# LoRA B split moved on-chip per tile, with reworked prologue loads and step order

A Trainium2 kernel in raw Bass, reviewed for correctness before it was run.

## The reference

~~~python
import numpy as np
import jax
import jax.numpy as jnp
def _softmax(x, axis=-1):
    return jax.nn.softmax(x, axis=axis)
def _gelu(x):
    return jax.nn.gelu(x, approximate=True)
def _silu(x):
    return jax.nn.silu(x)
def _sigmoid(x):
    return jax.nn.sigmoid(x)
def _layernorm(x, axis=-1, eps=1e-05):
    m = jnp.mean(x, axis=axis, keepdims=True)
    v = jnp.var(x, axis=axis, keepdims=True)
    return (x - m) / jnp.sqrt(v + eps)
def _scatter_add(tgt, idx, src, axis=0):
    return tgt.at[idx].add(src)
def _segment_sum(src, seg, n):
    return jax.ops.segment_sum(src, seg, n)
kernel_name = 'mk_cond_resid_d2_seqx_r8_666c73'
def setup_inputs(seed: int=0):
    np.random.seed(seed)
    _w = jnp.asarray
    def _rec_inputs():
        import jax
        import jax.numpy as jnp
        _rk = jax.random.key(seed)
        x = -7.109e-05 + 0.9999 * jax.random.normal(jax.random.fold_in(_rk, 1), (128, 32, 512), jnp.float32)
        _lenS = 32 - jax.random.randint(jax.random.fold_in(_rk, 7), (128,), 0, max(1, 32 // 4) + 1, jnp.int32)
        _lenS2 = 32 - jax.random.randint(jax.random.fold_in(_rk, 8), (128,), 0, max(1, 32 // 4) + 1, jnp.int32)
        itok_B_0_31 = jax.random.randint(jax.random.fold_in(_rk, 11), (128,), 0, 32, jnp.int32)
        itok_B_0_23 = jax.random.randint(jax.random.fold_in(_rk, 12), (128,), 0, 24, jnp.int32)
        return (x, itok_B_0_31, itok_B_0_23)
    x, itok_B_0_31, itok_B_0_23 = _rec_inputs()
    def _L0_cond_setup():
        import jax, jax.numpy as jnp
        import numpy as np
        S, C, D = (32, 32, 32)
        B, T = (64, 512)
        key = jax.random.key(seed)
        k_x, k_w, k_s = jax.random.split(key, 3)
        x = jax.random.normal(k_x, (B, C, T), dtype=jnp.float32)
        subjects = jax.random.randint(k_s, (B,), 0, S, dtype=jnp.int64)
        std = float(np.sqrt(2.0 / (C + D)))
        weights = jax.random.normal(k_w, (S, C, D), dtype=jnp.float32) * std * (1.0 / np.sqrt(C))
        biases = jnp.zeros((S, 1, D), dtype=jnp.float32)
        return {'x': x, 'subjects': subjects, 'weights': weights, 'biases': biases}
    _L0_cond_all = _L0_cond_setup()
    _L0_cond_in = {k: v for k, v in _L0_cond_all.items() if k in ('weights', 'biases')}
    del _L0_cond_all
    def _L1_cond_setup():
        import jax, jax.numpy as jnp
        import numpy as np
        R = 16
        ALPHA = 32
        SCALING = ALPHA / R
        SLOTS = 32
        IN_F = 512
        OUT_F = 512
        B, T = (8, 128)
        key = jax.random.key(seed)
        k1, k2, k3, k4, k5, k6 = jax.random.split(key, 6)
        x = jax.random.normal(k1, (B, T, IN_F), dtype=jnp.float32)
        adapter_mapping = jax.random.randint(k2, (B,), 0, SLOTS, dtype=jnp.int32)
        W = jax.random.normal(k3, (OUT_F, IN_F), dtype=jnp.float32) * 0.02
        b = jax.random.normal(k4, (OUT_F,), dtype=jnp.float32) * 0.02
        lora_As = jax.random.normal(k5, (SLOTS, IN_F, R), dtype=jnp.float32) * 0.02
        lora_Bs = jax.random.normal(k6, (SLOTS, R, OUT_F), dtype=jnp.float32) * 0.02
        return {'x': x, 'adapter_mapping': adapter_mapping, 'W': W, 'b': b, 'lora_As': lora_As, 'lora_Bs': lora_Bs}
    _L1_cond_all = _L1_cond_setup()
    _L1_cond_in = {k: v for k, v in _L1_cond_all.items() if k in ('W', 'b', 'lora_As', 'lora_Bs')}
    del _L1_cond_all
    return {'x': x, 'itok_B_0_31': itok_B_0_31, 'itok_B_0_23': itok_B_0_23, 'L0_cond_weights': _L0_cond_in['weights'], 'L0_cond_biases': _L0_cond_in['biases'], 'L1_cond_W': _L1_cond_in['W'], 'L1_cond_b': _L1_cond_in['b'], 'L1_cond_lora_As': _L1_cond_in['lora_As'], 'L1_cond_lora_Bs': _L1_cond_in['lora_Bs']}
def reference(x, itok_B_0_31, itok_B_0_23, L0_cond_weights, L0_cond_biases, L1_cond_W, L1_cond_b, L1_cond_lora_As, L1_cond_lora_Bs):
    import jax
    import jax.numpy as jnp
    def _L0_cond_ref(x, subjects, weights, biases):
        import jax, jax.numpy as jnp
        import numpy as np
        S, C, D = (32, 32, 32)
        B, T = (64, 512)
        w = weights[subjects]
        b = biases[subjects]
        out = jnp.einsum('bct,bcd->bdt', x, w)
        return out + jnp.transpose(b, (0, 2, 1))
    def _L1_cond_ref(x, adapter_mapping, W, b, lora_As, lora_Bs):
        import jax, jax.numpy as jnp
        import numpy as np
        R = 16
        ALPHA = 32
        SCALING = ALPHA / R
        SLOTS = 32
        IN_F = 512
        OUT_F = 512
        B, T = (8, 128)
        base_out = jnp.einsum('bti,oi->bto', x, W) + b
        A = lora_As[adapter_mapping]
        Bm = lora_Bs[adapter_mapping]
        lora_h = jnp.einsum('bti,bir->btr', x, A)
        lora_out = jnp.einsum('btr,bro->bto', lora_h, Bm)
        return base_out + lora_out * SCALING
    x = x + _L0_cond_ref(x, itok_B_0_31, L0_cond_weights, L0_cond_biases)
    x = x + _L1_cond_ref(x, itok_B_0_23, L1_cond_W, L1_cond_b, L1_cond_lora_As, L1_cond_lora_Bs)
    return x
_drawn_inputs = setup_inputs
def setup_inputs(seed=0):
    import zlib
    import numpy as np
    out = dict(_drawn_inputs(seed))
    spreads = {'L0_cond_biases': (0.0, 0.1)}
    factors = {'L1_cond_b': 3.384}
    for name, (base, spread) in spreads.items():
        noise = np.random.default_rng([zlib.crc32(name.encode()), seed]).standard_normal(out[name].shape)
        drawn = base * np.exp(spread * noise) if base else spread * noise
        out[name] = jnp.asarray(drawn.astype(out[name].dtype))
    for name, factor in factors.items():
        out[name] = (out[name] * factor).astype(out[name].dtype)
    return out
~~~

## The kernel before

This version passed the check below.

~~~python
from contextlib import ExitStack
import concourse.bass as bass
from concourse import mybir
BATCH, ROWS, FEAT = 128, 32, 512
SLOTS, RANK = 32, 16
P = 128
PER_TILE = P // ROWS
TILES = BATCH // PER_TILE
CHUNKS = FEAT // P
HALF = FEAT // 2
HCOLS = PER_TILE * RANK
SCALING = 2.0
WROW = 2 * (HALF + HCOLS)
def build(nc, x, subj, slot, w0, b0, w1, b1, lora_a, lora_b, out):
    fp32 = mybir.dt.float32
    f32r = mybir.dt.float32r
    i32 = mybir.dt.int32
    ALU = mybir.AluOpType
    AX = mybir.AxisListType
    ACT = mybir.ActivationFunctionType
    x_t = x.rearrange("(n b) c f -> n (b c) f", b=PER_TILE)
    out_t = out.rearrange("(n b) c f -> n (b c) f", b=PER_TILE)
    b_split = nc.dram_tensor("b_split", (2, SLOTS, RANK, FEAT), fp32, kind="Internal").ap()
    def tile_of(tiles, t):
        return tiles[t] if isinstance(t, int) else tiles[bass.ds(t, 1)].rearrange("a p f -> (a p) f")
    ctx = ExitStack()
    with ctx:
        def sb(name, shape, dt=fp32):
            return ctx.enter_context(nc.sbuf_tensor(name, shape, dt))
        def ps(name, shape):
            return ctx.enter_context(nc.psum_tensor(name, shape, fp32))
        def sem(name):
            return ctx.enter_context(nc.semaphore(name))
        index = sb("index", [1, 2, BATCH], i32)
        subj_row = sb("subj_row", [SLOTS, BATCH], i32)
        subj_f = sb("subj_f", [SLOTS, BATCH])
        number = sb("number", [SLOTS, 1], i32)
        number_f = sb("number_f", [SLOTS, 1])
        one_hot = sb("one_hot", [SLOTS, BATCH])
        b0_rows = sb("b0_rows", [SLOTS, P])
        bias0 = sb("bias0", [P, TILES])
        ident = sb("ident", [P, P])
        eye_rows = sb("eye_rows", [P, ROWS])
        h_mask = sb("h_mask", [P, P])
        w_nat = sb("w_nat", [P, CHUNKS, FEAT])
        w_sum = sb("w_sum", [P, CHUNKS, FEAT])
        w_cat = sb("w_cat", [P, 2, CHUNKS, WROW], f32r)
        bias1 = sb("bias1", [P, FEAT])
        s_raw = sb("s_raw", [P, SLOTS, ROWS])
        s_sum = sb("s_sum", [P, SLOTS, ROWS])
        s_all = sb("s_all", [P, SLOTS, 2, ROWS], f32r)
        a_raw = sb("a_raw", [P, SLOTS, CHUNKS * RANK])
        a_all = sb("a_all", [P, SLOTS, 2, CHUNKS * RANK], f32r)
        b_raw = sb("b_raw", [P, SLOTS * RANK // P, FEAT])
        b_all = sb("b_all", [P, 2, SLOTS * RANK // P, FEAT], f32r)
        x_raw = [sb(f"x_raw{u}", [P, FEAT]) for u in range(2)]
        x_hi = [sb(f"x_hi{u}", [P, FEAT], f32r) for u in range(2)]
        x_lo = [sb(f"x_lo{u}", [P, FEAT], f32r) for u in range(2)]
        w_blk = [sb(f"w_blk{u}", [P, 2, P], f32r) for u in range(2)]
        b_t = [sb(f"b_t{u}", [P, FEAT], f32r) for u in range(2)]
        x2 = sb("x2", [P, FEAT])
        x2t_hi = [sb(f"x2t_hi{u}", [P, CHUNKS, P], f32r) for u in range(2)]
        x2t_lo = [sb(f"x2t_lo{u}", [P, CHUNKS, P], f32r) for u in range(2)]
        h_m = sb("h_m", [P, P])
        ht_hi = sb("ht_hi", [P, P], f32r)
        ht_lo = sb("ht_lo", [P, P], f32r)
        out_sb = [sb(f"out_sb{u}", [P, FEAT]) for u in range(2)]
        x2_ps = ps("x2_ps", [P, FEAT])
        x2t_ps = ps("x2t_ps", [P, CHUNKS, P])
        ht_ps = ps("ht_ps", [P, P])
        out_ps = [ps(f"out_ps{u}", [P, 2, FEAT]) for u in range(2)]
        wt_ps = [out_ps[0][:, 0, :], out_ps[0][:, 1, :], out_ps[1][:, 0, :], out_ps[1][:, 1, :]]
        a_at = [HALF, 2 * HALF + HCOLS]
        second = [slice(HALF, 2 * HALF + HCOLS), slice(HALF + HCOLS, WROW)]
        h_at = [0, HALF]
        o_at = [HCOLS, 0]
        index_in, subj_in, b0_in, b1_in, s_in, a_in, b_in = (sem(n) for n in (
            "index_in", "subj_in", "b0_in", "b1_in", "s_in", "a_in", "b_in"))
        w_in = [sem(f"w_in{c}") for c in range(CHUNKS)]
        x_in = [sem(f"x_in{u}") for u in range(2)]
        b_got = [sem(f"b_got{u}") for u in range(2)]
        stored = [sem(f"stored{u}") for u in range(2)]
        consts, blanks, masks, blocks_zeroed = sem("consts"), sem("blanks"), sem("masks"), sem("blocks_zeroed")
        as_float, one_hot_done, b0_spread, bias0_raw, bias0_done = (sem(n) for n in (
            "as_float", "one_hot_done", "b0_spread", "bias0_raw", "bias0_done"))
        wt_done, w_summed, w_hi_done, w_lo_done = (sem(n) for n in (
            "wt_done", "w_summed", "w_hi_done", "w_lo_done"))
        s_summed, s_hi_done, s_lo_done = sem("s_summed"), sem("s_hi_done"), sem("s_lo_done")
        a_hi_done, a_lo_done = sem("a_hi_done"), sem("a_lo_done")
        b_hi_done, b_lo_done, b_saved = sem("b_hi_done"), sem("b_lo_done"), sem("b_saved")
        x_hi_done, x_lo_done = sem("x_hi_done"), sem("x_lo_done")
        blk_done, a_done = sem("blk_done"), sem("a_done")
        x2_done, x2_moved, x2t_done, x2t_hi_done, x2t_lo_done = (sem(n) for n in (
            "x2_done", "x2_moved", "x2t_done", "x2t_hi_done", "x2t_lo_done"))
        h_done, h_masked, ht_done, ht_hi_done, ht_lo_done = (sem(n) for n in (
            "h_done", "h_masked", "ht_done", "ht_hi_done", "ht_lo_done"))
        out_done = sem("out_done")
        out_moved = [sem(f"out_moved{u}") for u in range(2)]
        def in_pairs(eng, step):
            pairs = TILES // 2
            for u in range(2):
                step(u, u, 0, TILES)
            with eng.Fori(1, pairs - 3) as pair:
                for u in range(2):
                    step(2 * pair + u, u, pair, TILES)
            for pair in range(pairs - 3, pairs):
                for u in range(2):
                    t = 2 * pair + u
                    step(t, u, pair, TILES - 1 - t)
        def is_first(pair):
            return isinstance(pair, int) and pair == 0
        def four_of(which, t, engine):
            return nc.values_load_multi_w_load_instructions(
                index[0:1, which, bass.ds(t * PER_TILE, PER_TILE)], engines=[engine],
                min_val=0, max_val=SLOTS - 1,
                skip_runtime_bounds_check_because="indices name one of the SLOTS")[1]
        def w_block(part, c):
            at = P * c + (HCOLS if c >= CHUNKS // 2 else 0)
            return w_cat[:, part, :, at:at + P]
        def w_sum_block(c):
            return w_sum[:, :, P * c:P * (c + 1)]
        block = ctx.enter_context(nc.Block())
        @block.sync
        def _(sp):
            sp.dma_start(index[:, 0, :], subj.rearrange("(a n) -> a n", a=1)).then_inc(index_in, 16)
            for j in range(PER_TILE):
                sp.dma_start(s_raw[ROWS * j:ROWS * (j + 1)], w0.rearrange("s c d -> c s d")).then_inc(s_in, 16)
            sp.dma_start(a_raw[:], lora_a.rearrange("s (p k) r -> p s (k r)", k=CHUNKS)).then_inc(a_in, 16)
            sp.dma_start(index[:, 1, :], slot.rearrange("(a n) -> a n", a=1)).then_inc(index_in, 16)
            sp.dma_start(b_raw[:], lora_b.rearrange("(g s) r o -> (s r) g o", g=SLOTS * RANK // P)).then_inc(b_in, 16)
            sp.dma_start(bias1[:], b1.rearrange("(a n) -> a n", a=1).to_broadcast([P, FEAT])).then_inc(b1_in, 16)
            def load_x(t, u):
                if not isinstance(t, int) or t >= 2:
                    sp.wait_ge(x_hi_done, t - 1)
                    sp.wait_ge(x_lo_done, t - 1)
                sp.dma_start(x_raw[u][:], tile_of(x_t, t)).then_inc(x_in[u], 16)
            def take_b(t, u):
                slots = four_of(1, t, mybir.EngineType.SP)
                for j in range(PER_TILE):
                    sp.dma_start(b_t[u][32 * j:32 * j + 32, :].bitcast(fp32),
                                 b_split[:, bass.ds(slots[j], 1), :, :].rearrange("h a r o -> (h a) r o")).then_inc(b_got[u], 16)
            for t in range(2, 5):
                load_x(t, t % 2)
            rows = b_split.rearrange("h (g s) r o -> h (s r) g o", g=SLOTS * RANK // P)
            sp.wait_ge(b_hi_done, 1)
            sp.dma_start(rows[0], b_all[:, 0, :, :].bitcast(fp32)).then_inc(b_saved, 16)
            sp.wait_ge(b_lo_done, 1)
            sp.dma_start(rows[1], b_all[:, 1, :, :].bitcast(fp32)).then_inc(b_saved, 16)
            sp.wait_ge(index_in, 32)
            sp.wait_ge(b_saved, 32)
            for u in range(2):
                take_b(u, u)
            def step(t, u, pair, left):
                if left >= 5:
                    load_x(t + 5, 1 - u)
                if left >= 2:
                    sp.wait_ge(out_done, t + 1)
                    take_b(t + 2, u)
                sp.wait_ge(out_moved[u], pair + 1)
                sp.dma_start(tile_of(out_t, t), out_sb[u][:]).then_inc(stored[u], 16)
            in_pairs(sp, step)
            for u in range(2):
                sp.wait_ge(stored[u], 16 * (TILES // 2))
        @block.gpsimd
        def _(pool):
            pool.memset(ident[:], 0.0).then_inc(blanks, 1)
            pool.wait_ge(blanks, 1)
            pool.affine_select(out=ident[:], in_=ident[:], compare_op=ALU.not_equal, fill=1.0, base=0,
                               pattern=[[-1, P]], channel_multiplier=1).then_inc(consts, 1)
            pool.iota(number[:], pattern=[[0, 1]], base=0, channel_multiplier=1).then_inc(consts, 1)
            pool.memset(w_sum[:], 0.0).then_inc(blanks, 1)
            pool.wait_ge(blanks, 2)
            pool.affine_select(out=w_sum[:], in_=w_sum[:], compare_op=ALU.not_equal, fill=1.0, base=0,
                               pattern=[[1, CHUNKS], [-1, FEAT]], channel_multiplier=CHUNKS).then_inc(consts, 1)
            def lo_of_x(t, u):
                pool.wait_ge(x_hi_done, t + 1)
                pool.tensor_tensor(x_lo[u][:], x_raw[u][:], x_hi[u][:].bitcast(fp32), ALU.subtract).then_inc(x_lo_done, 1)
            def place_a(t, u):
                slots = four_of(1, t, mybir.EngineType.Pool)
                for j in range(PER_TILE):
                    at = a_at[u] + RANK * j
                    last = pool.tensor_copy(
                        w_cat[:, :, :, at:at + RANK],
                        a_all[:, bass.ds(slots[j], 1), :, :].rearrange("p a h (k r) -> p (a h) k r", k=CHUNKS))
                last.then_inc(a_done, 1)
            lo_of_x(0, 0)
            lo_of_x(1, 1)
            lo_of_x(2, 0)
            pool.wait_ge(index_in, 32)
            pool.wait_ge(a_hi_done, 1)
            pool.wait_ge(a_lo_done, 1)
            for u in range(2):
                place_a(u, u)
            def step(t, u, pair, left):
                if left >= 3:
                    lo_of_x(t + 3, 1 - u)
                if left >= 2:
                    pool.wait_ge(h_done, t + 1)
                    place_a(t + 2, u)
            in_pairs(pool, step)
        @block.scalar
        def _(act):
            for u in range(2):
                act.dma_start(x_raw[u][:], x_t[u]).then_inc(x_in[u], 16)
                if u == 0:
                    act.dma_start(subj_row[:], subj.rearrange("(a n) -> a n", a=1).to_broadcast([SLOTS, BATCH])).then_inc(subj_in, 16)
                    act.dma_start(b0_rows[:, 0:ROWS], b0.rearrange("s a d -> s (a d)")).then_inc(b0_in, 16)
            for c in range(CHUNKS):
                act.dma_start(w_nat[:, c, :], w1[P * c:P * (c + 1), :]).then_inc(w_in[c], 16)
            def hi_of_x(t, u, pair):
                act.wait_ge(x_in[u], 16 * pair + 16)
                act.copy(x_hi[u][:], x_raw[u][:]).then_inc(x_hi_done, 1)
            def place_w(t, u):
                subjects = four_of(0, t, mybir.EngineType.Activation)
                for j in range(PER_TILE):
                    rows = slice(ROWS * j, ROWS * (j + 1))
                    last = act.copy(w_blk[u][rows, :, rows],
                                    s_all[rows, bass.ds(subjects[j], 1), :, :].rearrange("p a h d -> p (a h) d"))
                last.then_inc(blk_done, 1)
            def move_x2(t, u):
                act.wait_ge(x2_done, t + 1)
                if not isinstance(t, int) or t >= 1:
                    act.wait_ge(x2t_done, t)
                bias = bias0[:, t:t + 1] if isinstance(t, int) else bias0[:, bass.ds(t, 1)]
                act.activation(x2[:], x2_ps[:], ACT.Identity, bias=bias).then_inc(x2_moved, 1)
            def hi_of_x2t(t, u):
                act.wait_ge(x2t_done, t + 1)
                act.copy(x2t_hi[u][:], x2t_ps[:]).then_inc(x2t_hi_done, 1)
            hi_of_x(0, 0, 0)
            act.wait_ge(s_summed, 1)
            act.copy(s_all[:, :, 0, :], s_sum[:]).then_inc(s_hi_done, 1)
            hi_of_x(1, 1, 0)
            act.wait_ge(blocks_zeroed, 1)
            act.wait_ge(index_in, 32)
            act.wait_ge(s_hi_done, 1)
            act.wait_ge(s_lo_done, 1)
            for u in range(2):
                place_w(u, u)
            act.wait_ge(b0_in, 16)
            for j in range(1, PER_TILE):
                last = act.copy(b0_rows[:, ROWS * j:ROWS * (j + 1)], b0_rows[:, 0:ROWS])
            last.then_inc(b0_spread, 1)
            act.wait_ge(a_in, 16)
            act.copy(a_all[:, :, 0, :], a_raw[:]).then_inc(a_hi_done, 1)
            act.wait_ge(bias0_done, 1)
            move_x2(0, 0)
            hi_of_x(2, 0, 1)
            place_w(2, 0)
            for c in range(CHUNKS):
                act.wait_ge(w_summed, c + 1)
                act.copy(w_block(0, c), w_sum_block(c)).then_inc(w_hi_done, 1)
            hi_of_x2t(0, 0)
            move_x2(1, 1)
            act.wait_ge(b_in, 16)
            act.copy(b_all[:, 0, :, :], b_raw[:]).then_inc(b_hi_done, 1)
            def step(t, u, pair, left):
                if left >= 1:
                    hi_of_x2t(t + 1, 1 - u)
                if left >= 2:
                    move_x2(t + 2, u)
                act.wait_ge(ht_done, t + 1)
                act.copy(ht_hi[:], ht_ps[:]).then_inc(ht_hi_done, 1)
                if left >= 3:
                    hi_of_x(t + 3, 1 - u, pair + 1 + u)
                    place_w(t + 3, 1 - u)
            in_pairs(act, step)
        @block.vector
        def _(dve):
            for u in range(2):
                last = dve.memset(w_blk[u][:].bitcast(fp32), 0.0)
            last.then_inc(blocks_zeroed, 1)
            dve.memset(h_mask[:], 0.0).then_inc(masks, 1)
            dve.wait_ge(masks, 1)
            for j in range(PER_TILE):
                rows = slice(ROWS * j, ROWS * (j + 1))
                last = dve.memset(h_mask[rows, rows], SCALING)
            last.then_inc(masks, 1)
            dve.wait_ge(consts, 1)
            dve.reduce_sum(eye_rows[:], ident[:].rearrange("p (j d) -> p d j", j=PER_TILE), axis=AX.X).then_inc(masks, 1)
            dve.wait_ge(masks, 3)
            dve.wait_ge(s_in, 16 * PER_TILE)
            dve.tensor_tensor(s_sum[:], s_raw[:],
                              eye_rows[:].rearrange("p (a d) -> p a d", a=1).to_broadcast([P, SLOTS, ROWS]),
                              ALU.add).then_inc(s_summed, 1)
            dve.wait_ge(s_hi_done, 1)
            dve.tensor_tensor(s_all[:, :, 1, :], s_sum[:], s_all[:, :, 0, :].bitcast(fp32), ALU.subtract).then_inc(s_lo_done, 1)
            dve.wait_ge(subj_in, 16)
            dve.tensor_copy(subj_f[:], subj_row[:]).then_inc(as_float, 1)
            dve.wait_ge(consts, 2)
            dve.tensor_copy(number_f[:], number[:]).then_inc(as_float, 1)
            dve.wait_ge(as_float, 2)
            dve.tensor_scalar(one_hot[:], subj_f[:], number_f[:, 0:1], None, ALU.is_equal).then_inc(one_hot_done, 1)
            dve.wait_ge(bias0_raw, 1)
            for j in range(PER_TILE):
                rows = slice(ROWS * j, ROWS * (j + 1))
                last = dve.tensor_copy(bias0[rows, :], x2t_ps[rows, 0, :].rearrange("p (t j) -> p j t", j=PER_TILE)[:, j, :])
            last.then_inc(bias0_done, 1)
            def lo_of_a():
                dve.wait_ge(a_hi_done, 1)
                dve.tensor_tensor(a_all[:, :, 1, :], a_raw[:], a_all[:, :, 0, :].bitcast(fp32), ALU.subtract).then_inc(a_lo_done, 1)
            lo_of_a()
            dve.wait_ge(consts, 3)
            for c in range(CHUNKS):
                dve.wait_ge(wt_done, c + 1)
                dve.tensor_tensor(w_sum_block(c), wt_ps[c].rearrange("p (k o) -> p k o", k=CHUNKS), w_sum_block(c),
                                  ALU.add).then_inc(w_summed, 1)
            for c in range(CHUNKS):
                dve.wait_ge(w_hi_done, c + 1)
                dve.tensor_tensor(w_block(1, c), w_sum_block(c), w_block(0, c).bitcast(fp32),
                                  ALU.subtract).then_inc(w_lo_done, 1)
            def lo_of_x2t(t, u):
                dve.wait_ge(x2t_hi_done, t + 1)
                dve.tensor_tensor(x2t_lo[u][:], x2t_ps[:], x2t_hi[u][:].bitcast(fp32), ALU.subtract).then_inc(x2t_lo_done, 1)
            lo_of_x2t(0, 0)
            dve.wait_ge(b_hi_done, 1)
            dve.tensor_tensor(b_all[:, 1, :, :], b_raw[:], b_all[:, 0, :, :].bitcast(fp32), ALU.subtract).then_inc(b_lo_done, 1)
            dve.wait_ge(b1_in, 16)
            def step(t, u, pair, left):
                dve.wait_ge(h_done, t + 1)
                h = out_ps[u][:, 1, h_at[u]:h_at[u] + HCOLS].rearrange("p (j a r) -> p j a r", j=PER_TILE, a=1)
                dve.tensor_tensor(h_m[:].rearrange("p (j a r) -> p j a r", j=PER_TILE, a=2),
                                  h.to_broadcast([P, PER_TILE, 2, RANK]),
                                  h_mask[:].rearrange("p (j a r) -> p j a r", j=PER_TILE, a=2),
                                  ALU.mult).then_inc(h_masked, 1)
                if left >= 1:
                    lo_of_x2t(t + 1, 1 - u)
                dve.wait_ge(ht_hi_done, t + 1)
                dve.tensor_tensor(ht_lo[:], ht_ps[:], ht_hi[:].bitcast(fp32), ALU.subtract).then_inc(ht_lo_done, 1)
                dve.wait_ge(out_done, t + 1)
                if not is_first(pair):
                    dve.wait_ge(stored[u], 16 * pair)
                dve.tensor_tensor(out_sb[u][:, 0:HALF], out_ps[u][:, 0, 0:HALF], bias1[:, 0:HALF], ALU.add)
                dve.tensor_tensor(out_sb[u][:, HALF:], out_ps[u][:, 1, o_at[u]:o_at[u] + HALF],
                                  bias1[:, HALF:], ALU.add).then_inc(out_moved[u], 1)
            in_pairs(dve, step)
        @block.tensor
        def _(pe):
            def part(out_, left, right, start=False, stop=False):
                return pe.matmul(out_, left, right, start=start, stop=stop, skip_group_check=True)
            def to_x2(t, u):
                pe.wait_ge(blk_done, t + 1)
                if not isinstance(t, int) or t >= 1:
                    pe.wait_ge(x2_moved, t)
                pe.wait_ge(x_hi_done, t + 1)
                part(x2_ps[:], w_blk[u][:, 0, :], x_hi[u][:], start=True)
                part(x2_ps[:], w_blk[u][:, 1, :], x_hi[u][:])
                pe.wait_ge(x_lo_done, t + 1)
                part(x2_ps[:], w_blk[u][:, 0, :], x_lo[u][:], stop=True).then_inc(x2_done, 1)
            def turn_x2(t):
                pe.wait_ge(x2_moved, t + 1)
                for k in range(CHUNKS):
                    last = pe.transpose(x2t_ps[:, k, :], x2[:].rearrange("p (f k) -> p k f", k=CHUNKS)[:, k, :], ident[:])
                last.then_inc(x2t_done, 1)
            pe.wait_ge(one_hot_done, 1)
            pe.wait_ge(b0_spread, 1)
            pe.matmul(x2t_ps[:, 0, :], b0_rows[:], one_hot[:], start=True, stop=True).then_inc(bias0_raw, 1)
            to_x2(0, 0)
            for c in range(CHUNKS):
                pe.wait_ge(w_in[c], 16)
                for k in range(CHUNKS):
                    last = pe.transpose(wt_ps[c][:, P * k:P * (k + 1)],
                                        w_nat[:, c, :].rearrange("p (f k) -> p k f", k=CHUNKS)[:, k, :], ident[:])
                last.then_inc(wt_done, 1)
            turn_x2(0)
            to_x2(1, 1)
            pe.wait_ge(w_lo_done, CHUNKS)
            def step(t, u, pair, left):
                first_out, second_out = out_ps[u][:, 0, 0:HALF], out_ps[u][:, 1, 0:HALF + HCOLS]
                pe.wait_ge(x2t_hi_done, t + 1)
                pe.wait_ge(a_done, t + 1)
                if not is_first(pair):
                    pe.wait_ge(out_moved[u], pair)
                for k in range(CHUNKS):
                    part(second_out, x2t_hi[u][:, k, :], w_cat[:, 0, k, second[u]], start=(k == 0))
                    part(second_out, x2t_hi[u][:, k, :], w_cat[:, 1, k, second[u]])
                pe.wait_ge(x2t_lo_done, t + 1)
                for k in range(CHUNKS):
                    last = part(second_out, x2t_lo[u][:, k, :], w_cat[:, 0, k, second[u]])
                last.then_inc(h_done, 1)
                if left >= 1:
                    turn_x2(t + 1)
                if left >= 2:
                    to_x2(t + 2, u)
                for k in range(CHUNKS):
                    part(first_out, x2t_hi[u][:, k, :], w_cat[:, 0, k, 0:HALF], start=(k == 0))
                    part(first_out, x2t_hi[u][:, k, :], w_cat[:, 1, k, 0:HALF])
                pe.wait_ge(h_masked, t + 1)
                pe.transpose(ht_ps[:], h_m[:], ident[:]).then_inc(ht_done, 1)
                for k in range(CHUNKS):
                    part(first_out, x2t_lo[u][:, k, :], w_cat[:, 0, k, 0:HALF])
                halves = [(first_out, b_t[u][:, 0:HALF]),
                          (out_ps[u][:, 1, o_at[u]:o_at[u] + HALF], b_t[u][:, HALF:])]
                pe.wait_ge(b_got[u], 16 * PER_TILE * (pair + 1))
                pe.wait_ge(ht_hi_done, t + 1)
                for o, b in halves:
                    part(o, ht_hi[:], b)
                pe.wait_ge(ht_lo_done, t + 1)
                for o, b in halves:
                    last = part(o, ht_lo[:], b, stop=True)
                last.then_inc(out_done, 1)
            in_pairs(pe, step)
    return nc
_INS = ['x', 'itok_B_0_31', 'itok_B_0_23', 'L0_cond_weights', 'L0_cond_biases', 'L1_cond_W', 'L1_cond_b',
        'L1_cond_lora_As', 'L1_cond_lora_Bs']
def kernel(**inputs):
    import numpy as np
    import concourse.bacc as bacc
    from concourse.bass_utils import run_bass_kernel_spmd
    nc = bacc.Bacc("TRN2", target_bir_lowering=False, num_devices=1)
    arrays, args = {}, []
    for name in _INS:
        a = np.ascontiguousarray(inputs[name])
        arrays[f"in_{name}"] = a
        args.append(nc.dram_tensor(f"in_{name}", a.shape, mybir.dt.from_np(a.dtype), kind="ExternalInput").ap())
    out = nc.dram_tensor("out", (BATCH, ROWS, FEAT), mybir.dt.float32, kind="ExternalOutput").ap()
    build(nc, *args, out)
    result = run_bass_kernel_spmd(nc, [arrays], core_ids=[0])
    return result.results[0]["out"]
~~~

## The change

The change drops the DRAM round trip that stored high and low parts of `lora_b`. Each tile now loads its four raw B slots twice into 32-row groups; ScalarE multiplies by a row mask into `b_mid`, and VectorE subtracts to leave the high part in the upper 16 rows and the low part in the lower 16. The A load is halved so its split starts earlier, the W loads move to the SP queue, and a tiny ScalarE copy brings the first activation early. The h transpose moves ahead of the next x2 matmuls so that its high and low parts are ready sooner.

~~~diff
--- before.py
+++ after.py
@@ -19,9 +19,8 @@
     AX = mybir.AxisListType
     ACT = mybir.ActivationFunctionType
     x_t = x.rearrange("(n b) c f -> n (b c) f", b=PER_TILE)
     out_t = out.rearrange("(n b) c f -> n (b c) f", b=PER_TILE)
-    b_split = nc.dram_tensor("b_split", (2, SLOTS, RANK, FEAT), fp32, kind="Internal").ap()
     def tile_of(tiles, t):
         return tiles[t] if isinstance(t, int) else tiles[bass.ds(t, 1)].rearrange("a p f -> (a p) f")
     ctx = ExitStack()
     with ctx:
@@ -50,16 +49,18 @@
         s_sum = sb("s_sum", [P, SLOTS, ROWS])
         s_all = sb("s_all", [P, SLOTS, 2, ROWS], f32r)
         a_raw = sb("a_raw", [P, SLOTS, CHUNKS * RANK])
         a_all = sb("a_all", [P, SLOTS, 2, CHUNKS * RANK], f32r)
-        b_raw = sb("b_raw", [P, SLOTS * RANK // P, FEAT])
-        b_all = sb("b_all", [P, 2, SLOTS * RANK // P, FEAT], f32r)
+        lo_rows = sb("lo_rows", [P, 1])
         x_raw = [sb(f"x_raw{u}", [P, FEAT]) for u in range(2)]
         x_hi = [sb(f"x_hi{u}", [P, FEAT], f32r) for u in range(2)]
         x_lo = [sb(f"x_lo{u}", [P, FEAT], f32r) for u in range(2)]
         w_blk = [sb(f"w_blk{u}", [P, 2, P], f32r) for u in range(2)]
+        b_raw = [sb(f"b_raw{u}", [P, FEAT]) for u in range(2)]
+        b_mid = sb("b_mid", [P, FEAT], f32r)
         b_t = [sb(f"b_t{u}", [P, FEAT], f32r) for u in range(2)]
         x2 = sb("x2", [P, FEAT])
+        spare = sb("spare", [P, 1])
         x2t_hi = [sb(f"x2t_hi{u}", [P, CHUNKS, P], f32r) for u in range(2)]
         x2t_lo = [sb(f"x2t_lo{u}", [P, CHUNKS, P], f32r) for u in range(2)]
         h_m = sb("h_m", [P, P])
         ht_hi = sb("ht_hi", [P, P], f32r)
@@ -73,22 +74,23 @@
         a_at = [HALF, 2 * HALF + HCOLS]
         second = [slice(HALF, 2 * HALF + HCOLS), slice(HALF + HCOLS, WROW)]
         h_at = [0, HALF]
         o_at = [HCOLS, 0]
-        index_in, subj_in, b0_in, b1_in, s_in, a_in, b_in = (sem(n) for n in (
-            "index_in", "subj_in", "b0_in", "b1_in", "s_in", "a_in", "b_in"))
+        index_in, subj_in, b0_in, b1_in, s_in = (sem(n) for n in (
+            "index_in", "subj_in", "b0_in", "b1_in", "s_in"))
+        a_in = [sem(f"a_in{n}") for n in range(2)]
         w_in = [sem(f"w_in{c}") for c in range(CHUNKS)]
         x_in = [sem(f"x_in{u}") for u in range(2)]
-        b_got = [sem(f"b_got{u}") for u in range(2)]
+        b_in = [sem(f"b_in{u}") for u in range(2)]
         stored = [sem(f"stored{u}") for u in range(2)]
         consts, blanks, masks, blocks_zeroed = sem("consts"), sem("blanks"), sem("masks"), sem("blocks_zeroed")
         as_float, one_hot_done, b0_spread, bias0_raw, bias0_done = (sem(n) for n in (
             "as_float", "one_hot_done", "b0_spread", "bias0_raw", "bias0_done"))
         wt_done, w_summed, w_hi_done, w_lo_done = (sem(n) for n in (
             "wt_done", "w_summed", "w_hi_done", "w_lo_done"))
         s_summed, s_hi_done, s_lo_done = sem("s_summed"), sem("s_hi_done"), sem("s_lo_done")
         a_hi_done, a_lo_done = sem("a_hi_done"), sem("a_lo_done")
-        b_hi_done, b_lo_done, b_saved = sem("b_hi_done"), sem("b_lo_done"), sem("b_saved")
+        b_mid_done, b_done = sem("b_mid_done"), sem("b_done")
         x_hi_done, x_lo_done = sem("x_hi_done"), sem("x_lo_done")
         blk_done, a_done = sem("blk_done"), sem("a_done")
         x2_done, x2_moved, x2t_done, x2t_hi_done, x2t_lo_done = (sem(n) for n in (
             "x2_done", "x2_moved", "x2t_done", "x2t_hi_done", "x2t_lo_done"))
@@ -113,8 +115,10 @@
             return nc.values_load_multi_w_load_instructions(
                 index[0:1, which, bass.ds(t * PER_TILE, PER_TILE)], engines=[engine],
                 min_val=0, max_val=SLOTS - 1,
                 skip_runtime_bounds_check_because="indices name one of the SLOTS")[1]
+        def half_slots(n):
+            return slice(SLOTS // 2 * n, SLOTS // 2 * (n + 1))
         def w_block(part, c):
             at = P * c + (HCOLS if c >= CHUNKS // 2 else 0)
             return w_cat[:, part, :, at:at + P]
         def w_sum_block(c):
@@ -124,38 +128,37 @@
         def _(sp):
             sp.dma_start(index[:, 0, :], subj.rearrange("(a n) -> a n", a=1)).then_inc(index_in, 16)
             for j in range(PER_TILE):
                 sp.dma_start(s_raw[ROWS * j:ROWS * (j + 1)], w0.rearrange("s c d -> c s d")).then_inc(s_in, 16)
-            sp.dma_start(a_raw[:], lora_a.rearrange("s (p k) r -> p s (k r)", k=CHUNKS)).then_inc(a_in, 16)
+            for n in range(2):
+                sp.dma_start(a_raw[:, half_slots(n), :],
+                             lora_a[half_slots(n)].rearrange("s (p k) r -> p s (k r)", k=CHUNKS)).then_inc(a_in[n], 16)
             sp.dma_start(index[:, 1, :], slot.rearrange("(a n) -> a n", a=1)).then_inc(index_in, 16)
-            sp.dma_start(b_raw[:], lora_b.rearrange("(g s) r o -> (s r) g o", g=SLOTS * RANK // P)).then_inc(b_in, 16)
-            sp.dma_start(bias1[:], b1.rearrange("(a n) -> a n", a=1).to_broadcast([P, FEAT])).then_inc(b1_in, 16)
+            for c in range(CHUNKS):
+                sp.dma_start(w_nat[:, c, :], w1[P * c:P * (c + 1), :]).then_inc(w_in[c], 16)
             def load_x(t, u):
                 if not isinstance(t, int) or t >= 2:
                     sp.wait_ge(x_hi_done, t - 1)
                     sp.wait_ge(x_lo_done, t - 1)
                 sp.dma_start(x_raw[u][:], tile_of(x_t, t)).then_inc(x_in[u], 16)
             def take_b(t, u):
                 slots = four_of(1, t, mybir.EngineType.SP)
                 for j in range(PER_TILE):
-                    sp.dma_start(b_t[u][32 * j:32 * j + 32, :].bitcast(fp32),
-                                 b_split[:, bass.ds(slots[j], 1), :, :].rearrange("h a r o -> (h a) r o")).then_inc(b_got[u], 16)
-            for t in range(2, 5):
-                load_x(t, t % 2)
-            rows = b_split.rearrange("h (g s) r o -> h (s r) g o", g=SLOTS * RANK // P)
-            sp.wait_ge(b_hi_done, 1)
-            sp.dma_start(rows[0], b_all[:, 0, :, :].bitcast(fp32)).then_inc(b_saved, 16)
-            sp.wait_ge(b_lo_done, 1)
-            sp.dma_start(rows[1], b_all[:, 1, :, :].bitcast(fp32)).then_inc(b_saved, 16)
+                    rows = lora_b[bass.ds(slots[j], 1)]
+                    sp.dma_start(b_raw[u][32 * j:32 * j + 32, :],
+                                 rows.to_broadcast([2, RANK, FEAT])).then_inc(b_in[u], 16)
             sp.wait_ge(index_in, 32)
-            sp.wait_ge(b_saved, 32)
-            for u in range(2):
-                take_b(u, u)
+            take_b(0, 0)
+            load_x(2, 0)
+            load_x(3, 1)
+            take_b(1, 1)
+            sp.dma_start(bias1[:], b1.rearrange("(a n) -> a n", a=1).to_broadcast([P, FEAT])).then_inc(b1_in, 16)
+            load_x(4, 0)
             def step(t, u, pair, left):
                 if left >= 5:
                     load_x(t + 5, 1 - u)
                 if left >= 2:
-                    sp.wait_ge(out_done, t + 1)
+                    sp.wait_ge(b_done, t + 1)
                     take_b(t + 2, u)
                 sp.wait_ge(out_moved[u], pair + 1)
                 sp.dma_start(tile_of(out_t, t), out_sb[u][:]).then_inc(stored[u], 16)
             in_pairs(sp, step)
@@ -186,10 +189,10 @@
             lo_of_x(0, 0)
             lo_of_x(1, 1)
             lo_of_x(2, 0)
             pool.wait_ge(index_in, 32)
-            pool.wait_ge(a_hi_done, 1)
-            pool.wait_ge(a_lo_done, 1)
+            pool.wait_ge(a_hi_done, 2)
+            pool.wait_ge(a_lo_done, 2)
             for u in range(2):
                 place_a(u, u)
             def step(t, u, pair, left):
                 if left >= 3:
@@ -204,10 +207,15 @@
                 act.dma_start(x_raw[u][:], x_t[u]).then_inc(x_in[u], 16)
                 if u == 0:
                     act.dma_start(subj_row[:], subj.rearrange("(a n) -> a n", a=1).to_broadcast([SLOTS, BATCH])).then_inc(subj_in, 16)
                     act.dma_start(b0_rows[:, 0:ROWS], b0.rearrange("s a d -> s (a d)")).then_inc(b0_in, 16)
-            for c in range(CHUNKS):
-                act.dma_start(w_nat[:, c, :], w1[P * c:P * (c + 1), :]).then_inc(w_in[c], 16)
+            act.wait_ge(masks, 1)
+            act.copy(spare[:], h_mask[:, 0:1])
+            def mid_of_b(t, u, pair):
+                act.wait_ge(b_in[u], 16 * PER_TILE * (pair + 1))
+                if not isinstance(t, int) or t >= 1:
+                    act.wait_ge(b_done, t)
+                act.mul(b_mid[:], b_raw[u][:], lo_rows[:, 0:1]).then_inc(b_mid_done, 1)
             def hi_of_x(t, u, pair):
                 act.wait_ge(x_in[u], 16 * pair + 16)
                 act.copy(x_hi[u][:], x_raw[u][:]).then_inc(x_hi_done, 1)
             def place_w(t, u):
@@ -239,10 +247,11 @@
             act.wait_ge(b0_in, 16)
             for j in range(1, PER_TILE):
                 last = act.copy(b0_rows[:, ROWS * j:ROWS * (j + 1)], b0_rows[:, 0:ROWS])
             last.then_inc(b0_spread, 1)
-            act.wait_ge(a_in, 16)
-            act.copy(a_all[:, :, 0, :], a_raw[:]).then_inc(a_hi_done, 1)
+            for n in range(2):
+                act.wait_ge(a_in[n], 16)
+                act.copy(a_all[:, half_slots(n), 0, :], a_raw[:, half_slots(n), :]).then_inc(a_hi_done, 1)
             act.wait_ge(bias0_done, 1)
             move_x2(0, 0)
             hi_of_x(2, 0, 1)
             place_w(2, 0)
@@ -250,17 +259,18 @@
                 act.wait_ge(w_summed, c + 1)
                 act.copy(w_block(0, c), w_sum_block(c)).then_inc(w_hi_done, 1)
             hi_of_x2t(0, 0)
             move_x2(1, 1)
-            act.wait_ge(b_in, 16)
-            act.copy(b_all[:, 0, :, :], b_raw[:]).then_inc(b_hi_done, 1)
+            mid_of_b(0, 0, 0)
             def step(t, u, pair, left):
                 if left >= 1:
                     hi_of_x2t(t + 1, 1 - u)
+                act.wait_ge(ht_done, t + 1)
+                act.copy(ht_hi[:], ht_ps[:]).then_inc(ht_hi_done, 1)
                 if left >= 2:
                     move_x2(t + 2, u)
-                act.wait_ge(ht_done, t + 1)
-                act.copy(ht_hi[:], ht_ps[:]).then_inc(ht_hi_done, 1)
+                if left >= 1:
+                    mid_of_b(t + 1, 1 - u, pair + u)
                 if left >= 3:
                     hi_of_x(t + 3, 1 - u, pair + 1 + u)
                     place_w(t + 3, 1 - u)
             in_pairs(act, step)
@@ -276,9 +286,11 @@
                 last = dve.memset(h_mask[rows, rows], SCALING)
             last.then_inc(masks, 1)
             dve.wait_ge(consts, 1)
             dve.reduce_sum(eye_rows[:], ident[:].rearrange("p (j d) -> p d j", j=PER_TILE), axis=AX.X).then_inc(masks, 1)
-            dve.wait_ge(masks, 3)
+            dve.reduce_sum(lo_rows[:], ident[:].rearrange("p (j d) -> p j d", j=PER_TILE)[:, :, RANK:],
+                           axis=AX.XY).then_inc(masks, 1)
+            dve.wait_ge(masks, 4)
             dve.wait_ge(s_in, 16 * PER_TILE)
             dve.tensor_tensor(s_sum[:], s_raw[:],
                               eye_rows[:].rearrange("p (a d) -> p a d", a=1).to_broadcast([P, SLOTS, ROWS]),
                               ALU.add).then_inc(s_summed, 1)
@@ -294,12 +306,13 @@
             for j in range(PER_TILE):
                 rows = slice(ROWS * j, ROWS * (j + 1))
                 last = dve.tensor_copy(bias0[rows, :], x2t_ps[rows, 0, :].rearrange("p (t j) -> p j t", j=PER_TILE)[:, j, :])
             last.then_inc(bias0_done, 1)
-            def lo_of_a():
-                dve.wait_ge(a_hi_done, 1)
-                dve.tensor_tensor(a_all[:, :, 1, :], a_raw[:], a_all[:, :, 0, :].bitcast(fp32), ALU.subtract).then_inc(a_lo_done, 1)
-            lo_of_a()
+            for n in range(2):
+                slots = half_slots(n)
+                dve.wait_ge(a_hi_done, n + 1)
+                dve.tensor_tensor(a_all[:, slots, 1, :], a_raw[:, slots, :], a_all[:, slots, 0, :].bitcast(fp32),
+                                  ALU.subtract).then_inc(a_lo_done, 1)
             dve.wait_ge(consts, 3)
             for c in range(CHUNKS):
                 dve.wait_ge(wt_done, c + 1)
                 dve.tensor_tensor(w_sum_block(c), wt_ps[c].rearrange("p (k o) -> p k o", k=CHUNKS), w_sum_block(c),
@@ -311,10 +324,12 @@
             def lo_of_x2t(t, u):
                 dve.wait_ge(x2t_hi_done, t + 1)
                 dve.tensor_tensor(x2t_lo[u][:], x2t_ps[:], x2t_hi[u][:].bitcast(fp32), ALU.subtract).then_inc(x2t_lo_done, 1)
             lo_of_x2t(0, 0)
-            dve.wait_ge(b_hi_done, 1)
-            dve.tensor_tensor(b_all[:, 1, :, :], b_raw[:], b_all[:, 0, :, :].bitcast(fp32), ALU.subtract).then_inc(b_lo_done, 1)
+            def parts_of_b(t, u):
+                dve.wait_ge(b_mid_done, t + 1)
+                dve.tensor_tensor(b_t[u][:], b_raw[u][:], b_mid[:].bitcast(fp32), ALU.subtract).then_inc(b_done, 1)
+            parts_of_b(0, 0)
             dve.wait_ge(b1_in, 16)
             def step(t, u, pair, left):
                 dve.wait_ge(h_done, t + 1)
                 h = out_ps[u][:, 1, h_at[u]:h_at[u] + HCOLS].rearrange("p (j a r) -> p j a r", j=PER_TILE, a=1)
@@ -325,8 +340,10 @@
                 if left >= 1:
                     lo_of_x2t(t + 1, 1 - u)
                 dve.wait_ge(ht_hi_done, t + 1)
                 dve.tensor_tensor(ht_lo[:], ht_ps[:], ht_hi[:].bitcast(fp32), ALU.subtract).then_inc(ht_lo_done, 1)
+                if left >= 1:
+                    parts_of_b(t + 1, 1 - u)
                 dve.wait_ge(out_done, t + 1)
                 if not is_first(pair):
                     dve.wait_ge(stored[u], 16 * pair)
                 dve.tensor_tensor(out_sb[u][:, 0:HALF], out_ps[u][:, 0, 0:HALF], bias1[:, 0:HALF], ALU.add)
@@ -378,20 +395,20 @@
                     last = part(second_out, x2t_lo[u][:, k, :], w_cat[:, 0, k, second[u]])
                 last.then_inc(h_done, 1)
                 if left >= 1:
                     turn_x2(t + 1)
+                pe.wait_ge(h_masked, t + 1)
+                pe.transpose(ht_ps[:], h_m[:], ident[:]).then_inc(ht_done, 1)
                 if left >= 2:
                     to_x2(t + 2, u)
                 for k in range(CHUNKS):
                     part(first_out, x2t_hi[u][:, k, :], w_cat[:, 0, k, 0:HALF], start=(k == 0))
                     part(first_out, x2t_hi[u][:, k, :], w_cat[:, 1, k, 0:HALF])
-                pe.wait_ge(h_masked, t + 1)
-                pe.transpose(ht_ps[:], h_m[:], ident[:]).then_inc(ht_done, 1)
                 for k in range(CHUNKS):
                     part(first_out, x2t_lo[u][:, k, :], w_cat[:, 0, k, 0:HALF])
                 halves = [(first_out, b_t[u][:, 0:HALF]),
                           (out_ps[u][:, 1, o_at[u]:o_at[u] + HALF], b_t[u][:, HALF:])]
-                pe.wait_ge(b_got[u], 16 * PER_TILE * (pair + 1))
+                pe.wait_ge(b_done, t + 1)
                 pe.wait_ge(ht_hi_done, t + 1)
                 for o, b in halves:
                     part(o, ht_hi[:], b)
                 pe.wait_ge(ht_lo_done, t + 1)
~~~

## The check

The check is the build for the chip, then a run in the instruction-level simulator with its race detector on. The run must end, and the outputs must be finite and agree with the reference within bounds. The ways it can end:

A. it passes
B. a data race: two accesses to the same memory (SBUF, PSUM or DRAM) that nothing orders, a PSUM bank conflict among them
C. a semaphore race: a wait that different increments can meet, or an increment or clear that is not ordered with a wait and can change what the wait sees
D. deadlock or hang: instructions wait on each other for ever, whether the build finds the cycle, the simulator stops, or the run times out
E. NaN or inf turns up in an output or on the way
F. wrong values: finite, but they differ from the reference by more than the check allows
G. a read of memory that was never written or still holds another tile's data, or an access out of bounds
H. the build refuses the kernel: no space, an operand or instruction that the hardware rules do not allow, or a check of the builder such as low-precision accumulation
I. the chip stops the program with an error

## The review, before the run

**Least trusted place: the early ScalarE copy.** ScalarE runs `act.wait_ge(masks, 1)` and then `act.copy(spare[:], h_mask[:, 0:1])`, which reads column 0 of `h_mask` on all 128 partitions.

- The first increment of `masks` comes from `dve.memset(h_mask[:], 0.0)`, so the read is not of unwritten memory.
- VectorE waits for the same value and then runs `dve.memset(h_mask[rows, rows], SCALING)`. For j = 0 this writes partitions 0–31, columns 0–31, which includes column 0.
- Both instructions are released by `masks >= 1`. ScalarE signals nothing that VectorE waits for before the memset, and ScalarE does not wait for `masks >= 2`.
- So the read and the write of `h_mask[0:32, 0]` are unordered. They are close in time too: ScalarE has only three or four DMA issues ahead of its wait.
- `spare` is never read, so no output value changes, but the access pair is a race all the same. Waiting for 2 would have ordered it.

**B split, data.**
- `lo_rows` sums `ident` over columns with d >= 16, so it is 1 where p % 32 >= 16 and 0 elsewhere.
- Upper rows: `b_mid` = 0 and `b_t` = round(b). Lower rows: `b_mid` = round(b) and `b_t` = b − round(b). This matches the (j, a, r) order of `h_m`.
- ScalarE's read of `lo_rows` is ordered. VectorE waits `masks >= 4` before the op that raises `s_summed`, and ScalarE waits for `s_summed` earlier.

**`b_raw[u]`.** Each `take_b` adds 4 × 16 = 64 to `b_in[u]`, and `mid_of_b` waits for 64·(pair+1). The call `mid_of_b(t + 1, 1 - u, pair + u)` gives the right pair for both parities. Reuse for t+2 waits `b_done >= t+1`. VectorE has then read it, and ScalarE has too, through `b_mid_done`.

**`b_mid`.** One buffer. `mid_of_b(t)` waits `b_done >= t`, so the subtract of t−1 is finished.

**`b_t[u]`.** `parts_of_b(t+1, 1-u)` runs in VectorE's step t, after that engine waited `out_done >= t` in step t−1. The PE reads of the old contents are over.

**Counts.** `mid_of_b` and `parts_of_b` each run once in the prologue and 31 times under `left >= 1`, so 32 increments. PE's last wait is `b_done >= 32`.

**Step order and deadlock.**
- ScalarE step t needs `x2t_done` t+2, `ht_done` t+1, then `x2_done` t+3. PE emits turn, h transpose and `to_x2` in that order.
- `mid_of_b(t+1)` needs a DMA issued in SP step t−1, behind `x_hi_done` t+3 and `b_done` t, both of which come earlier.
- VectorE's new wait on `b_mid_done` t+2 depends on PE's `to_x2(t+2)`, which does not need that result. No cycle was found.
- In the prologue, `load_x(4, 0)` is last on SP, and nothing needed for `x_hi_done` 3 sits behind it.

**PSUM.** `ht_ps` is rewritten after PE waited for `ht_hi_done` and `ht_lo_done` of the previous step. `h` is read from bank 1 of `out_ps[u]` while PE writes other banks.

**A halves.** `a_all` and `a_raw` are touched in disjoint slot ranges with `a_in[n]` per half. Pool waits for 2 on both counts.

**W loads.** Each chunk keeps its own `w_in[c]`; only the issuing queue changed.

**Build.** SBUF use falls. The [32, 512] destination against a [2, 16, 512] source has the same shapes as the old load, now with a zero source step, which the Trainium skill's "DMA: Bandwidth & Descriptors" page allows for a source. A per-partition scale operand is legal on ScalarE according to "ScalarE: Activation LUTs".

**Numerics.** `b_t`'s high rows are rounded by VectorE and the subtracted value by ScalarE. A difference could only be one unit of the reduced format.

Chances: A 10%, B 79%, C 2%, D 2%, E 1%, F 2%, G 1%, H 3%, I 0%.

Forecast: B.

## The result

The version failed with a data race.

~~~text
RaceCondition: Single-core race (core 0)
READ(h_mask) without proper synchronization with prior op WRITE(h_mask) which is DVE instruction #4, but this READ is only synchronized with DVE instructions through #3.
Prior Instruction I-1550 : DVE Memset wait:S[masks]>=1 out=[dt.float32@h_mask_set:[[128, 32], [1, 32]]] mode=Const constant=1073741824 
Current Instruction I-921 : ACT TensorCopy wait:S[masks]>=1 out=[dt.float32@spare_set:[[1, 128], [1, 1]]] in=[dt.float32@h_mask_set:[[128, 128], [1, 1]]] 
~~~

## The repair

A later version passed the same check. Against the failing version:

~~~diff
--- before.py
+++ after.py
@@ -208,7 +208,7 @@
                 if u == 0:
                     act.dma_start(subj_row[:], subj.rearrange("(a n) -> a n", a=1).to_broadcast([SLOTS, BATCH])).then_inc(subj_in, 16)
                     act.dma_start(b0_rows[:, 0:ROWS], b0.rearrange("s a d -> s (a d)")).then_inc(b0_in, 16)
-            act.wait_ge(masks, 1)
+            act.wait_ge(masks, 2)
             act.copy(spare[:], h_mask[:, 0:1])
             def mid_of_b(t, u, pair):
                 act.wait_ge(b_in[u], 16 * PER_TILE * (pair + 1))
~~~

## Why

**The fault.** The lines at fault are the new pair on ScalarE:

`act.wait_ge(masks, 1)`
`act.copy(spare[:], h_mask[:, 0:1])`

VectorE fills `h_mask` in two stages. First `dve.memset(h_mask[:], 0.0).then_inc(masks, 1)` clears the whole buffer and brings `masks` to 1. Then, after `dve.wait_ge(masks, 1)`, four calls of `last = dve.memset(h_mask[rows, rows], SCALING)` write the diagonal blocks. Only the last of the four carries an increment, which brings `masks` to 2.

`masks >= 1` therefore says that the clear is done and nothing more. The same value releases VectorE's first block memset and ScalarE's copy. No other wait lies between the two, in either direction.

They touch the same bytes. The copy reads column 0 on all 128 partitions. The block for j = 0 covers partitions 0 to 31 and columns 0 to 31, so it includes column 0 on 32 partitions. The blocks for j = 1 to 3 start at columns 32, 64 and 96 and do not meet the read.

**How the message comes about.**
- VectorE's first four memory instructions in order are the two `w_blk` memsets, the clear of `h_mask`, and the j = 0 block. Counted from 1, the clear is #3 and the block is #4.
- The tool says the read "is only synchronized with DVE instructions through #3", which is exactly what `masks >= 1` proves.
- The prior instruction is printed with `out=[dt.float32@h_mask_set:[[128, 32], [1, 32]]]` and `constant=1073741824`. That constant is 0x40000000, the fp32 pattern of 2.0, which is `SCALING`.
- Both instructions are printed with `wait:S[masks]>=1`.

**The repair.** It changes one line to `act.wait_ge(masks, 2)`. The second increment sits on the j = 3 memset, and the other three blocks precede it on VectorE. ScalarE now reads only after all four blocks are written. No later line writes `h_mask`, so the read has no write left to meet.

This cures the race; it does not merely quiet the check. The read gains a real dependency on the last writer. It brings no cycle either: VectorE reaches `masks = 2` by waiting only on its own first increment, before its wait on `consts`.

Nothing else differs between the failing and the passing version. The per-tile B split, the halved A load, the moved W loads, the reordered step and the count of 4 in `dve.wait_ge(masks, 4)` all stand as they were in the version that passed. They had no part in the failure.

**What is not settled.** The run shows that the pair was unordered. It does not show whether the two accesses overlapped in time or which value the copy picked up. Pointing the copy at a buffer with no second write stage would also remove the conflict; that is not run.

## On a chip

On a chip the copy could pick up 0.0 or 2.0 on partitions 0 to 31, but `spare` is never read, so by the code no output would change. The skill page "Trainium Architecture — The Big Picture" does call unsynchronised access to the same memory a real hazard, and its example of a hardware error is PSUM, whereas `h_mask` is in SBUF; no chip run is shown.

## The review in hindsight

The review was right in both letter and place. The deciding step was to ask which increment `masks >= 1` stands for and what VectorE writes after it: "Both instructions are released by `masks >= 1`." It then set the j = 0 block against the read of column 0 and found the overlap on partitions 0–31. The tool names that same pair. It also gave the cure that later passed: "Waiting for 2 would have ordered it."

It did not let the unused `spare` excuse the race, since the race detector judges the access pair and not the output.

One loose detail did not affect the result. It says ScalarE has "only three or four DMA issues ahead of its wait". The loop issues exactly four: two of `x_raw`, one of `subj_row` and one of `b0_rows`.

## What to carry to other kernels

When an added instruction borrows an existing buffer as a convenient source, list every write to that buffer and check, for each one that overlaps the read, that something, such as a semaphore wait, orders the two, whichever comes first. A semaphore's first value may mark only the first stage of a fill, such as a clear that later writes build on. A result that nobody uses does not excuse the read: the race detector judges the pair of accesses, not the output.
